# Order of the VectorE residual splits in the first shared-MLP group, with removal of unused semaphore names

A Trainium2 kernel in raw Bass, reviewed for correctness before it was run.

## The reference

~~~python
import numpy as np
import jax
import jax.numpy as jnp
def _softmax(x, axis=-1):
    return jax.nn.softmax(x, axis=axis)
def _gelu(x):
    return jax.nn.gelu(x, approximate=True)
def _silu(x):
    return jax.nn.silu(x)
def _sigmoid(x):
    return jax.nn.sigmoid(x)
def _layernorm(x, axis=-1, eps=1e-05):
    m = jnp.mean(x, axis=axis, keepdims=True)
    v = jnp.var(x, axis=axis, keepdims=True)
    return (x - m) / jnp.sqrt(v + eps)
def _scatter_add(tgt, idx, src, axis=0):
    return tgt.at[idx].add(src)
def _segment_sum(src, seg, n):
    return jax.ops.segment_sum(src, seg, n)
kernel_name = 'mk_cond_resid_d2_seqx_r8_5a7c06'
def setup_inputs(seed: int=0):
    np.random.seed(seed)
    _w = jnp.asarray
    def _rec_inputs():
        import jax
        import jax.numpy as jnp
        _rk = jax.random.key(seed)
        x = -0.0002071 + 1 * jax.random.normal(jax.random.fold_in(_rk, 1), (16, 128, 128), jnp.float32)
        _lenS = 128 - jax.random.randint(jax.random.fold_in(_rk, 7), (16,), 0, max(1, 128 // 4) + 1, jnp.int32)
        _lenS2 = 128 - jax.random.randint(jax.random.fold_in(_rk, 8), (16,), 0, max(1, 128 // 4) + 1, jnp.int32)
        cond_8 = jax.random.uniform(jax.random.fold_in(_rk, 11), (16, 8), jnp.float32, 0.0, 0.983423)
        return (x, cond_8)
    x, cond_8 = _rec_inputs()
    def _L0_cond_setup():
        import jax, jax.numpy as jnp
        import numpy as np
        R = 16
        ALPHA = 32.0
        SCALING = ALPHA / R
        key = jax.random.key(seed)
        ks = jax.random.split(key, 6)
        B, T, C, O, E = (16, 1500, 128, 128, 8)
        x = jax.random.normal(ks[0], (B, T, C), dtype=jnp.float32)
        w = jax.random.uniform(ks[1], (B, E), dtype=jnp.float32)
        W_base = jax.random.normal(ks[2], (O, C), dtype=jnp.float32) * 0.02
        b_base = jax.random.normal(ks[3], (O,), dtype=jnp.float32) * 0.02
        As = jax.random.normal(ks[4], (E, R, C), dtype=jnp.float32) * 0.02
        Bs = jax.random.normal(ks[5], (E, O, R), dtype=jnp.float32) * 0.02
        return {'x': x, 'w': w, 'W_base': W_base, 'b_base': b_base, 'As': As, 'Bs': Bs}
    _L0_cond_all = _L0_cond_setup()
    _L0_cond_in = {k: v for k, v in _L0_cond_all.items() if k in ('W_base', 'b_base', 'As', 'Bs')}
    del _L0_cond_all
    def _L1_cond_setup():
        import jax, jax.numpy as jnp
        import numpy as np
        TOP_K = 2
        NUM_MOE_LAYERS = 12
        def _gemma_mlp(x, gate_w, up_w, down_w):
            g = jnp.einsum('bsh,hi->bsi', x, gate_w)
            u = jnp.einsum('bsh,hi->bsi', x, up_w)
            return jnp.einsum('bsi,ih->bsh', jax.nn.gelu(g, approximate=True) * u, down_w)
        key = jax.random.key(seed)
        ks = jax.random.split(key, 8)
        B, S, H, I, E = (32, 32, 128, 512, 8)
        std = 0.02
        return {'x': jax.random.normal(ks[0], (B, S, H), jnp.float32), 'router_logits': jax.random.normal(ks[1], (B, E), jnp.float32), 'skill_gate': jax.random.normal(ks[2], (E, H, I), jnp.float32) * std, 'skill_up': jax.random.normal(ks[3], (E, H, I), jnp.float32) * std, 'skill_down': jax.random.normal(ks[4], (E, I, H), jnp.float32) * std, 'shared_gate': jax.random.normal(ks[5], (H, I), jnp.float32) * std, 'shared_up': jax.random.normal(ks[6], (H, I), jnp.float32) * std, 'shared_down': jax.random.normal(ks[7], (I, H), jnp.float32) * std}
    _L1_cond_all = _L1_cond_setup()
    _L1_cond_in = {k: v for k, v in _L1_cond_all.items() if k in ('skill_gate', 'skill_up', 'skill_down', 'shared_gate', 'shared_up', 'shared_down')}
    del _L1_cond_all
    return {'x': x, 'cond_8': cond_8, 'L0_cond_W_base': _L0_cond_in['W_base'], 'L0_cond_b_base': _L0_cond_in['b_base'], 'L0_cond_As': _L0_cond_in['As'], 'L0_cond_Bs': _L0_cond_in['Bs'], 'L1_cond_skill_gate': _L1_cond_in['skill_gate'], 'L1_cond_skill_up': _L1_cond_in['skill_up'], 'L1_cond_skill_down': _L1_cond_in['skill_down'], 'L1_cond_shared_gate': _L1_cond_in['shared_gate'], 'L1_cond_shared_up': _L1_cond_in['shared_up'], 'L1_cond_shared_down': _L1_cond_in['shared_down']}
def reference(x, cond_8, L0_cond_W_base, L0_cond_b_base, L0_cond_As, L0_cond_Bs, L1_cond_skill_gate, L1_cond_skill_up, L1_cond_skill_down, L1_cond_shared_gate, L1_cond_shared_up, L1_cond_shared_down):
    import jax
    import jax.numpy as jnp
    def _L0_cond_ref(x, w, W_base, b_base, As, Bs):
        import jax, jax.numpy as jnp
        import numpy as np
        R = 16
        ALPHA = 32.0
        SCALING = ALPHA / R
        out = jnp.einsum('btc,oc->bto', x, W_base) + b_base
        h = jnp.einsum('btc,erc->bter', x, As)
        lora = jnp.einsum('bter,eor,be->bto', h, Bs, w)
        return out + lora * SCALING
    def _L1_cond_ref(x, router_logits, skill_gate, skill_up, skill_down, shared_gate, shared_up, shared_down):
        import jax, jax.numpy as jnp
        import numpy as np
        TOP_K = 2
        NUM_MOE_LAYERS = 12
        def _gemma_mlp(x, gate_w, up_w, down_w):
            g = jnp.einsum('bsh,hi->bsi', x, gate_w)
            u = jnp.einsum('bsh,hi->bsi', x, up_w)
            return jnp.einsum('bsi,ih->bsh', jax.nn.gelu(g, approximate=True) * u, down_w)
        B = x.shape[0]
        E = skill_gate.shape[0]
        rw = jax.nn.softmax(router_logits.astype(jnp.float32), axis=-1)
        w, sel = jax.lax.top_k(rw, TOP_K)
        w = w / w.sum(axis=-1, keepdims=True)
        w = w.astype(x.dtype)
        scale = 1.0 / NUM_MOE_LAYERS
        w = scale * w + (1.0 - scale) * jax.lax.stop_gradient(w)
        dense_w = jnp.zeros((B, E), x.dtype).at[jnp.arange(B)[:, None], sel].add(w)
        def step(acc, params):
            g, u, d, we = params
            return (acc + we[:, None, None] * _gemma_mlp(x, g, u, d), None)
        out, _ = jax.lax.scan(step, jnp.zeros_like(x), (skill_gate, skill_up, skill_down, dense_w.T))
        out = out + _gemma_mlp(x, shared_gate, shared_up, shared_down)
        return out
    x = x + _L0_cond_ref(x, cond_8, L0_cond_W_base, L0_cond_b_base, L0_cond_As, L0_cond_Bs)
    x = x + _L1_cond_ref(x, cond_8, L1_cond_skill_gate, L1_cond_skill_up, L1_cond_skill_down, L1_cond_shared_gate, L1_cond_shared_up, L1_cond_shared_down)
    return x
_drawn_inputs = setup_inputs
def setup_inputs(seed=0):
    import zlib
    import numpy as np
    out = dict(_drawn_inputs(seed))
    spreads = {}
    factors = {'L0_cond_b_base': 2.833,
     'L1_cond_skill_gate': 6.454,
     'L1_cond_skill_up': 6.373,
     'L1_cond_skill_down': 6.376,
     'L1_cond_shared_gate': 4.61,
     'L1_cond_shared_up': 4.525,
     'L1_cond_shared_down': 4.518}
    for name, (base, spread) in spreads.items():
        noise = np.random.default_rng([zlib.crc32(name.encode()), seed]).standard_normal(out[name].shape)
        drawn = base * np.exp(spread * noise) if base else spread * noise
        out[name] = jnp.asarray(drawn.astype(out[name].dtype))
    for name, factor in factors.items():
        out[name] = (out[name] * factor).astype(out[name].dtype)
    return out
~~~

## The kernel before

This version passed the check below.

~~~python
from contextlib import ExitStack
import concourse.bass as bass
from concourse import mybir
F32 = mybir.dt.float32
F32R = mybir.dt.float32r
U32 = mybir.dt.uint32
I32 = mybir.dt.int32
ALU = mybir.AluOpType
ACT = mybir.ActivationFunctionType
LORA_SCALING = 2.0
GRAD_SCALE = 1.0 / 12.0
def lora_then_top2_moe(nc, x, cond, W_base, b_base, As, Bs, ex_gate, ex_up, ex_down,
                       sh_gate, sh_up, sh_down, out):
    B, S, H = x.shape
    E, _, I = ex_gate.shape
    R = As.shape[1]
    P = 128
    assert S == P and H == P and E * R == P and I == 512
    GB = I // S
    NG = B // GB
    NC = I // P
    WARM_UP = 5
    DN = NC * H
    GU = 4 * I
    G_HI, U_HI = 0, 2 * I
    with ExitStack() as ctx:
        def sb(name, shape, dt=F32):
            return ctx.enter_context(nc.sbuf_tensor(name, shape, dt))
        def sem(name):
            return ctx.enter_context(nc.semaphore(name))
        cond_sb = sb("cond_sb", [B, E])
        a_sb = sb("a_sb", [P, H])
        b_nat = sb("b_nat", [H, E, R])
        w_nat = sb("w_nat", [H, H])
        bias = sb("bias", [H, 1])
        ident = sb("ident", [P, P])
        ones = sb("ones", [B, P])
        zeros = sb("zeros", [P, P])
        bT = sb("bT", [P, H])
        wT = sb("wT", [H, H])
        cond_er = sb("cond_er", [B, E, R])
        lora_s = sb("lora_s", [P, B])
        top8 = sb("top8", [B, 8])
        top_idx = sb("top_idx", [B, 8], U32)
        top_idxf = sb("top_idxf", [B, 2])
        rt = sb("rt", [B, 32])
        rdiag = sb("rdiag", [B, 4, B])
        wgt = sb("wgt", [P, 2, B])
        eidx = sb("eidx", [1, 2 * B], I32)
        xn = sb("xn", [P, B, H])
        xT = sb("xT", [P, B, S])
        sB = sb("sB", [P, 2, GB, H])
        work = sb("work", [P, 4, I])
        x1s = sb("x1s", [P, B, 2, S], F32R)
        s1T = sb("s1T", [P, I])
        raw_sh = sb("raw_sh", [P, 2, I])
        raw_shd = sb("raw_shd", [P, NC, H])
        raw_ex = sb("raw_ex", [P, E, 2, I])
        wsh = sb("wsh", [P, GU], F32R)
        wshd = sb("wshd", [P, 2, NC, H], F32R)
        wex = sb("wex", [P, E * GU], F32R)
        wexd = sb("wexd", [P, E * DN])
        hT_hi = sb("hT_hi", [P, 2, I], F32R)
        hT_lo = sb("hT_lo", [P, 2, I], F32R)
        hT = sb("hT", [P, 2, I])
        xst = sb("xst", [P, 2, 2, S], F32R)
        def f32(ap):
            return ap.bitcast(F32)
        bank = [ctx.enter_context(nc.psum_tensor(f"bank{i}", [P, I], F32)) for i in range(8)]
        gate_ps = [bank[0], bank[2]]
        up_ps = [bank[1], bank[3]]
        ld_small = [sem(f"ld_{n}") for n in ("cond", "a", "b", "w", "bias")]
        ld_cond, ld_a, ld_b, ld_w, ld_bias = ld_small
        ld_x = [sem(f"ld_x{g}") for g in range(NG)]
        ld_sh_gate = sem("ld_sh_gate")
        ld_sh_up = sem("ld_sh_up")
        ld_sh_down = sem("ld_sh_down")
        ld_down = sem("ld_down")
        ld_ex = [sem("ld_ex_even"), sem("ld_ex_odd")]
        zeros_ready = sem("zeros_ready")
        consts = sem("consts")
        ident_zero = sem("ident_zero")
        rt_step = sem("rt_step")
        exp_done = sem("exp_done")
        gelu_table = sem("gelu_table")
        cond_er_ready = sem("cond_er_ready")
        setup_ps = sem("setup_ps")
        setup_sb = sem("setup_sb")
        sB_ready = sem("sB_ready")
        xT_ps = sem("xT_ps")
        xT_ready = sem("xT_ready")
        delta_ps = sem("delta_ps")
        weff_ready = sem("weff_ready")
        x1_ps = sem("x1_ps")
        x1_ready = sem("x1_ready")
        x1hi_ready = sem("x1hi_ready")
        x1lo_first = sem("x1lo_first")
        x1lo_later = sem("x1lo_later")
        sh_hi = sem("sh_hi")
        sh_lo = sem("sh_lo")
        sh_glo = sem("sh_glo")
        sh_dhi = sem("sh_dhi")
        sh_dlo = sem("sh_dlo")
        ex_hi = sem("ex_hi")
        ex_glo = sem("ex_glo")
        ex_ulo = sem("ex_ulo")
        gate_done = sem("gate_done")
        up_done = sem("up_done")
        gelu_done = sem("gelu_done")
        h_done = sem("h_done")
        hT_done = sem("hT_done")
        hT_ready = sem("hT_ready")
        hi_done = sem("hi_done")
        lo_done = sem("lo_done")
        down_done = sem("down_done")
        sum_done = sem("sum_done")
        sumT_done = sem("sumT_done")
        base_done = sem("base_done")
        xst_ready = sem("xst_ready")
        out_ready = sem("out_ready")
        st_out = sem("st_out")
        gelu_sb = [work[:, 0, :], work[:, 1, :]]
        h_sb = [work[:, 2, :], work[:, 3, :]]
        base = xT
        def x1_hi(g):
            return x1s[:, bass.ds(g * GB, GB), 0, :]
        def x1_lo(g):
            return x1s[:, bass.ds(g * GB, GB), 1, :]
        NU = NG * NC
        NE = 2 * B
        block = ctx.enter_context(nc.Block())
        @block.sync
        def _(sp):
            sp.dma_start(b_nat[:, :, :], Bs.rearrange("e o r -> o e r")).then_inc(ld_b, 16)
            sp.dma_start(xn[:, 0:GB, :], x[0:GB].rearrange("b s h -> s b h")).then_inc(ld_x[0], 16)
            sp.dma_start(w_nat[:, :], W_base).then_inc(ld_w, 16)
            def load_x(g):
                sp.dma_start(xn[:, g * GB:(g + 1) * GB, :],
                             x[g * GB:(g + 1) * GB].rearrange("b s h -> s b h")).then_inc(ld_x[g], 16)
            load_x(1)
            sp.dma_start(raw_sh[:, 0, :], sh_gate).then_inc(ld_sh_gate, 16)
            load_x(2)
            sp.dma_start(raw_sh[:, 1, :], sh_up).then_inc(ld_sh_up, 16)
            load_x(3)
            sp.dma_start(raw_shd[:, :, :], sh_down.rearrange("(c p) h -> p c h", p=P)).then_inc(ld_sh_down, 16)
            for e in range(E):
                if e >= 2:
                    sp.wait_ge(ld_ex[e % 2], 32 * (e // 2))
                sp.dma_start(raw_ex[:, e, 0, :], ex_gate[e]).then_inc(ld_ex[e % 2], 16)
                sp.dma_start(raw_ex[:, e, 1, :], ex_up[e]).then_inc(ld_ex[e % 2], 16)
            for half in range(2):
                e0 = half * E // 2
                sp.dma_start(wexd[:, e0 * DN:(e0 + E // 2) * DN].rearrange("p (n h) -> p n h", h=H),
                             ex_down[e0:e0 + E // 2].rearrange("e (c p) h -> p (e c) h", p=P)).then_inc(ld_down, 16)
            with sp.Fori(0, B) as b:
                sp.wait_ge(out_ready, b + 1)
                sp.dma_start(out[bass.ds(b, 1)].rearrange("b s h -> s (b h)"),
                             base[:, bass.ds(b, 1), :].rearrange("p b h -> p (b h)")).then_inc(st_out, 16)
            sp.wait_ge(st_out, 16 * B)
        @block.gpsimd
        def _(pool):
            pool.memset(ident[:, :], 0.0).then_inc(ident_zero, 1)
            pool.memset(ones[:, :], 1.0).then_inc(consts, 1)
            pool.wait_ge(ident_zero, 1)
            pool.affine_select(out=ident[:, :], in_=ident[:, :], compare_op=ALU.not_equal, fill=1.0,
                               base=0, pattern=[[-1, P]], channel_multiplier=1).then_inc(consts, 1)
            pool.wait_ge(sh_hi, 1)
            pool.tensor_tensor(wsh[:, I:2 * I], raw_sh[:, 0, :], f32(wsh[:, 0:I]), ALU.subtract).then_inc(sh_glo, 1)
            pool.wait_ge(ld_sh_down, 16)
            pool.tensor_copy(wshd[:, 0, :, :], raw_shd[:, :, :]).then_inc(sh_dhi, 1)
            pool.wait_ge(sh_dhi, 1)
            pool.tensor_tensor(wshd[:, 1, :, :], raw_shd[:, :, :], f32(wshd[:, 0, :, :]), ALU.subtract).then_inc(sh_dlo, 1)
            for g in range(1, NG):
                if g >= 2:
                    pool.wait_ge(x1_ready, g + 1)
                    pool.tensor_copy(x1_hi(g), xn[:, g * GB:(g + 1) * GB, :]).then_inc(x1hi_ready, 1)
                pool.wait_ge(x1hi_ready, g + 1)
                pool.tensor_tensor(x1_lo(g), xn[:, g * GB:(g + 1) * GB, :], f32(x1_hi(g)),
                                   ALU.subtract).then_inc(x1lo_later, 1)
            def stage(b, j):
                pool.tensor_copy(xst[:, j, :, :], f32(x1s[:, bass.ds(b, 1), :, :]).rearrange("p a v s -> p (a v) s")
                                 ).then_inc(xst_ready, 2)
            pool.wait_ge(x1lo_first, 1)
            pool.wait_ge(x1lo_later, NG - 1)
            for j in range(2):
                stage(j, j)
            with pool.Fori(0, E) as e:
                pool.wait_ge(ex_hi, 2 * e + 2)
                pool.tensor_tensor(wex[:, bass.ds(e * GU + U_HI + I, I)],
                                   raw_ex[:, bass.ds(e, 1), 1, :].rearrange("p a n -> p (a n)"),
                                   f32(wex[:, bass.ds(e * GU + U_HI, I)]), ALU.subtract).then_inc(ex_ulo, 1)
            with pool.Fori(1, B // 2) as i:
                for j in range(2):
                    pool.wait_ge(up_done, 4 * i + (NU + 2 * j - 2))
                    stage(2 * i + j, j)
        @block.scalar
        def _(act):
            act.dma_start(cond_sb[:, :], cond).then_inc(ld_cond, 16)
            act.dma_start(a_sb[:, :], As.rearrange("e r c -> (e r) c")).then_inc(ld_a, 16)
            act.dma_start(bias[:, :], b_base.rearrange("(o a) -> o a", a=1)).then_inc(ld_bias, 16)
            act.wait_ge(rt_step, 3)
            act.activation(rt[:, 8:16], top8[:, :], ACT.Exp, bias=rt[:, 0:1],
                           accum_out=rt[:, 1:2]).then_inc(exp_done, 1)
            def copy_xT(g):
                act.wait_ge(xT_ps, g + 1)
                act.copy(xT[:, g * GB:(g + 1) * GB, :], bank[4 + g][:, :].rearrange("p (b s) -> p b s", b=GB)
                         ).then_inc(xT_ready, 1)
            def split_x1_hi(g):
                act.wait_ge(x1_ready, g + 1)
                act.copy(x1_hi(g), xn[:, g * GB:(g + 1) * GB, :]).then_inc(x1hi_ready, 1)
            act.wait_ge(exp_done, 1)
            copy_xT(0)
            copy_xT(1)
            act.wait_ge(ld_sh_gate, 16)
            act.copy(wsh[:, 0:I], raw_sh[:, 0, :]).then_inc(sh_hi, 1)
            copy_xT(2)
            split_x1_hi(0)
            act.wait_ge(ld_sh_up, 16)
            act.copy(wsh[:, 2 * I:3 * I], raw_sh[:, 1, :]).then_inc(sh_hi, 1)
            copy_xT(3)
            split_x1_hi(1)
            act.activation(rt[:, 24:25], rt[:, 8:9], ACT.Gelu_apprx_tanh).then_inc(gelu_table, 1)
            def gelu(t, q):
                act.wait_ge(gate_done, t + 1)
                if not (isinstance(t, int) and t < 2):
                    act.wait_ge(h_done, t - 1)
                act.activation(gelu_sb[q], gate_ps[q][:, :], ACT.Gelu_apprx_tanh).then_inc(gelu_done, 1)
            def hi_shared(t, q):
                act.wait_ge(h_done, t + 1)
                if not (isinstance(t, int) and t < 2):
                    act.wait_ge(down_done, t - 1)
                act.copy(hT_hi[:, q, :], h_sb[q]).then_inc(hi_done, 1)
            def copy_hT(t, q):
                act.wait_ge(hT_done, t - (NU - 1))
                if not (isinstance(t, int) and t < NU + 2):
                    act.wait_ge(down_done, t - 1)
                act.copy(hT[:, q, :], bank[6 + q][:, :]).then_inc(hT_ready, 1)
            def split_hi(g, c):
                half = c % 2
                e = 2 * g + c // 2
                act.wait_ge(ld_ex[c // 2], 32 * g + 32)
                act.copy(wex[:, bass.ds(e * GU + half * U_HI, I)],
                         raw_ex[:, bass.ds(e, 1), half, :].rearrange("p a n -> p (a n)")).then_inc(ex_hi, 1)
            def base_copy(g):
                act.wait_ge(sumT_done, g + 1)
                act.copy(base[:, bass.ds(g * GB, GB), :],
                         bank[5][:, :].rearrange("p (b s) -> p b s", b=GB)).then_inc(base_done, 1)
            def shared_group(g):
                for c in range(NC):
                    t = NC * g + c
                    first = isinstance(g, int) and g == 0
                    if not first or c == 0:
                        split_hi(g, c)
                    if c == 1:
                        hi_shared(t - 1, 0)
                    gelu(t, c % 2)
                    if c > 1 or (c == 0 and not first):
                        hi_shared(t - 1, (c + 1) % 2)
                    if first and c > 0:
                        split_hi(g, c)
                    if c == 3 and not first:
                        base_copy(g - 1)
            shared_group(0)
            with act.Fori(1, NG) as g:
                shared_group(g)
            for n in range(4):
                gelu(NU + n, n % 2)
                if n == 0:
                    hi_shared(NU - 1, 1)
                else:
                    copy_hT(NU + n - 1, (n + 1) % 2)
                if n == 2:
                    base_copy(NG - 1)
            with act.Fori(4, NE - 3, 4) as n0:
                for n in range(4):
                    gelu(n0 + (NU + n), n % 2)
                    copy_hT(n0 + (NU + n - 1), (n + 1) % 2)
            copy_hT(NU + NE - 1, 1)
        @block.vector
        def _(dve):
            dve.memset(zeros[:, :], 0.0).then_inc(zeros_ready, 1)
            dve.wait_ge(ld_cond, 16)
            dve.tensor_scalar(cond_er[:, :, :], cond_sb[:, :].rearrange("b (e a) -> b e a", a=1).to_broadcast([B, E, R]),
                              LORA_SCALING, None, ALU.mult).then_inc(cond_er_ready, 1)
            dve.max(top8[:, :], cond_sb[:, :]).then_inc(rt_step, 1)
            dve.wait_ge(rt_step, 1)
            dve.max_index(top_idx[:, :], top8[:, :], cond_sb[:, :]).then_inc(rt_step, 1)
            dve.tensor_scalar(rt[:, 0:1], top8[:, 0:1], -1.0, None, ALU.mult).then_inc(rt_step, 1)
            def router_weights():
                dve.wait_ge(exp_done, 1)
                dve.reciprocal(rt[:, 2:3], rt[:, 1:2]).then_inc(rt_step, 1)
                dve.wait_ge(rt_step, 4)
                dve.tensor_scalar(rt[:, 16:18], rt[:, 8:10], rt[:, 2:3], None, ALU.mult).then_inc(rt_step, 1)
                dve.wait_ge(rt_step, 5)
                dve.tensor_tensor(rt[:, 3:4], rt[:, 16:17], rt[:, 17:18], ALU.add).then_inc(rt_step, 1)
                dve.wait_ge(rt_step, 6)
                dve.reciprocal(rt[:, 4:5], rt[:, 3:4]).then_inc(rt_step, 1)
                dve.wait_ge(rt_step, 7)
                dve.tensor_scalar(rt[:, 18:20], rt[:, 16:18], rt[:, 4:5], None, ALU.mult).then_inc(rt_step, 1)
                dve.wait_ge(rt_step, 8)
                dve.tensor_scalar(rt[:, 20:22], rt[:, 18:20], GRAD_SCALE, None, ALU.mult).then_inc(rt_step, 1)
                dve.wait_ge(rt_step, 9)
                dve.scalar_tensor_tensor(rt[:, 22:24], rt[:, 18:20], 1.0 - GRAD_SCALE, rt[:, 20:22],
                                         ALU.mult, ALU.add).then_inc(rt_step, 1)
                dve.tensor_copy(top_idxf[:, :], top_idx[:, 0:2]).then_inc(rt_step, 1)
            def router_diagonals():
                dve.wait_ge(consts, 2)
                dve.wait_ge(rt_step, 11)
                for k in range(2):
                    dve.tensor_scalar(rdiag[:, k, :], ident[0:B, 0:B], rt[:, 22 + k:23 + k], None,
                                      ALU.mult).then_inc(rt_step, 1)
                for k in range(2):
                    dve.tensor_scalar(rdiag[:, 2 + k, :], ident[0:B, 0:B], top_idxf[:, k:k + 1], float(DN),
                                      ALU.mult, ALU.mult).then_inc(rt_step, 1)
            def scale_B(g, bT=bT):
                if g >= 2:
                    dve.wait_ge(delta_ps, g - 1)
                dve.tensor_tensor(sB[:, g % 2, :, :],
                                  bT[:, :].rearrange("p (a o) -> p a o", a=1).to_broadcast([P, GB, H]),
                                  lora_s[:, g * GB:(g + 1) * GB].rearrange("p (b a) -> p b a", a=1)
                                  .to_broadcast([P, GB, H]), ALU.mult).then_inc(sB_ready, 1)
            def w_eff(g):
                dve.wait_ge(delta_ps, g + 1)
                dve.tensor_tensor(work[:, g, :].rearrange("p (b o) -> p b o", b=GB),
                                  bank[g][:, :].rearrange("p (b o) -> p b o", b=GB),
                                  wT[:, :].rearrange("p (a o) -> p a o", a=1).to_broadcast([P, GB, H]),
                                  ALU.add).then_inc(weff_ready, 1)
            def first_layer(g):
                dve.wait_ge(x1_ps, g + 1)
                dve.wait_ge(xT_ready, g + 1)
                dve.scalar_tensor_tensor(xn[:, g * GB:(g + 1) * GB, :],
                                         bank[4 + g][:, :].rearrange("p (b s) -> p b s", b=GB), bias[:, 0:1],
                                         xT[:, g * GB:(g + 1) * GB, :], ALU.add, ALU.add).then_inc(x1_ready, 1)
            dve.wait_ge(setup_ps, 1)
            dve.tensor_copy(lora_s[:, :], bank[5][:, 0:B]).then_inc(setup_sb, 1)
            dve.wait_ge(setup_ps, 2)
            dve.wait_ge(setup_sb, 1)
            scale_B(0, bank[7][:, 0:H])
            dve.tensor_copy(bT[:, :], bank[7][:, 0:H]).then_inc(setup_sb, 1)
            dve.wait_ge(setup_sb, 2)
            scale_B(1)
            dve.wait_ge(setup_ps, 3)
            dve.tensor_copy(wT[:, :], bank[6][:, 0:H]).then_inc(setup_sb, 1)
            router_weights()
            dve.wait_ge(setup_sb, 3)
            w_eff(0)
            scale_B(2)
            router_diagonals()
            w_eff(1)
            scale_B(3)
            dve.wait_ge(ld_bias, 16)
            first_layer(0)
            w_eff(2)
            dve.wait_ge(x1hi_ready, 1)
            dve.tensor_tensor(x1_lo(0), xn[:, 0:GB, :], f32(x1_hi(0)), ALU.subtract).then_inc(x1lo_first, 1)
            first_layer(1)
            w_eff(3)
            dve.wait_ge(sh_hi, 2)
            dve.tensor_tensor(wsh[:, 3 * I:4 * I], raw_sh[:, 1, :], f32(wsh[:, 2 * I:3 * I]),
                              ALU.subtract).then_inc(sh_lo, 1)
            first_layer(2)
            first_layer(3)
            dve.wait_ge(setup_ps, 4)
            dve.tensor_copy(wgt[:, :, :], bank[5][:, 0:2 * B].rearrange("p (k b) -> p k b", k=2)
                            ).then_inc(setup_sb, 1)
            dve.tensor_copy(eidx[:, :].rearrange("p (b k) -> p k b", k=2),
                            bank[5][0:1, 2 * B:4 * B].rearrange("p (k b) -> p k b", k=2)).then_inc(setup_sb, 1)
            def h_shared(t, q):
                dve.wait_ge(up_done, t + 1)
                dve.wait_ge(gelu_done, t + 1)
                if not (isinstance(t, int) and t < 2):
                    dve.wait_ge(lo_done, t - 1)
                dve.tensor_tensor(h_sb[q], up_ps[q][:, :], gelu_sb[q], ALU.mult).then_inc(h_done, 1)
            def h_expert(t, q, b, k):
                dve.wait_ge(up_done, t + 1)
                dve.wait_ge(gelu_done, t + 1)
                if isinstance(t, int) and t < NU + 2:
                    dve.wait_ge(lo_done, t - 1)
                dve.scalar_tensor_tensor(h_sb[q], up_ps[q][:, :], wgt[:, k, bass.ds(b, 1)], gelu_sb[q],
                                         ALU.mult, ALU.mult).then_inc(h_done, 1)
            def lo_shared(t, q):
                dve.wait_ge(hi_done, t + 1)
                if not (isinstance(t, int) and t < 2):
                    dve.wait_ge(down_done, t - 1)
                dve.tensor_tensor(hT_lo[:, q, :], h_sb[q], f32(hT_hi[:, q, :]), ALU.subtract).then_inc(lo_done, 1)
            def split_gate_lo(g, c):
                e = 2 * g + c // 2
                dve.wait_ge(ex_hi, NC * g + (c + 1))
                dve.tensor_tensor(wex[:, bass.ds(e * GU + I, I)],
                                  raw_ex[:, bass.ds(e, 1), 0, :].rearrange("p a n -> p (a n)"),
                                  f32(wex[:, bass.ds(e * GU, I)]), ALU.subtract).then_inc(ex_glo, 1)
            def sum_group(g):
                dve.wait_ge(down_done, NC * g + NC)
                if not (isinstance(g, int) and g == 0):
                    dve.wait_ge(sumT_done, g)
                dve.tensor_tensor(s1T[:, :].rearrange("p (b s) -> p b s", b=GB),
                                  bank[4][:, :].rearrange("p (b s) -> p b s", b=GB),
                                  xn[:, bass.ds(g * GB, GB), :], ALU.add).then_inc(sum_done, 1)
            def shared_group(g):
                for c in range(NC):
                    t = NC * g + c
                    first = isinstance(g, int) and g == 0
                    if c == 1:
                        lo_shared(t - 1, 0)
                    h_shared(t, c % 2)
                    if c > 1 or (c == 0 and not first):
                        lo_shared(t - 1, (c + 1) % 2)
                    if c == 1 and not first:
                        sum_group(g - 1)
                    if c == (0 if first else 1):
                        split_gate_lo(g, 0)
                    if c == 2:
                        split_gate_lo(g, 2)
            def result(b, j):
                of_b = base[:, bass.ds(b, 1), :].rearrange("p a h -> p (a h)")
                dve.wait_ge(down_done, 2 * b + (NU + 2))
                dve.tensor_tensor(of_b, bank[4 + j][:, 0:H], of_b, ALU.add).then_inc(out_ready, 1)
            shared_group(0)
            with dve.Fori(1, NG) as g:
                shared_group(g)
            dve.wait_ge(setup_sb, 5)
            for n in range(4):
                h_expert(NU + n, n % 2, n // 2, n % 2)
                if n == 0:
                    lo_shared(NU - 1, 1)
                if n == 1:
                    sum_group(NG - 1)
                if n == 3:
                    dve.wait_ge(base_done, NG)
                    result(0, 0)
            with dve.Fori(1, B // 2) as i:
                n0 = dve.snap(4 * i)
                for n in range(4):
                    h_expert(n0 + (NU + n), n % 2, 2 * i + n // 2, n % 2)
                    if n == 1:
                        result(2 * i - 1, 1)
                    if n == 3:
                        result(2 * i, 0)
            result(B - 1, 1)
        @block.tensor
        def _(pe):
            pe.wait_ge(zeros_ready, 1)
            for _ in range(WARM_UP):
                pe.matmul(bank[3][:, 0:P], zeros[:, :], zeros[:, :], start=True, stop=True)
            pe.wait_ge(consts, 2)
            pe.wait_ge(cond_er_ready, 1)
            pe.transpose(bank[5][:, 0:B], cond_er[:, :, :].rearrange("b e r -> b (e r)"), ident[0:B, 0:B]
                         ).then_inc(setup_ps, 1)
            pe.wait_ge(ld_b, 16)
            pe.transpose(bank[7][:, 0:H], b_nat[:, :, :].rearrange("o e r -> o (e r)"), ident[:, :]
                         ).then_inc(setup_ps, 1)
            def x_transposes(g):
                pe.wait_ge(ld_x[g], 16)
                for j in range(GB):
                    mm = pe.transpose(bank[4 + g][:, j * S:(j + 1) * S], xn[:, g * GB + j, :], ident[:, :])
                mm.then_inc(xT_ps, 1)
            def delta_w(g):
                pe.wait_ge(sB_ready, g + 1)
                pe.matmul(bank[g][:, :], a_sb[:, :], sB[:, g % 2, :, :].rearrange("p b o -> p (b o)"),
                          start=True, stop=True).then_inc(delta_ps, 1)
            def first_layer(g):
                pe.wait_ge(weff_ready, g + 1)
                pe.wait_ge(xT_ready, g + 1)
                for j in range(GB):
                    mm = pe.matmul(bank[4 + g][:, j * S:(j + 1) * S], work[:, g, j * H:(j + 1) * H],
                                   xT[:, g * GB + j, :], start=True, stop=True)
                mm.then_inc(x1_ps, 1)
            x_transposes(0)
            pe.wait_ge(ld_w, 16)
            pe.transpose(bank[6][:, 0:H], w_nat[:, :], ident[:, :]).then_inc(setup_ps, 1)
            pe.wait_ge(ld_a, 16)
            delta_w(0)
            pe.wait_ge(setup_sb, 3)
            x_transposes(1)
            delta_w(1)
            first_layer(0)
            delta_w(2)
            x_transposes(2)
            first_layer(1)
            delta_w(3)
            x_transposes(3)
            first_layer(2)
            pe.wait_ge(rt_step, 15)
            pe.wait_ge(x1_ready, 2)
            pe.matmul(bank[5][:, 0:4 * B], ones[:, :], rdiag[:, :, :].rearrange("p k b -> p (k b)"),
                      start=True, stop=True).then_inc(setup_ps, 1)
            first_layer(3)
            def gate_up_shared(g, c):
                q = c % 2
                t = NC * g + c
                if isinstance(t, int) and t < 2:
                    pe.wait_ge(weff_ready, 2 * t + 2)
                elif isinstance(t, int) and t < 4:
                    pe.wait_ge(h_done, t - 1)
                for first, ps, done in ((G_HI, gate_ps[q], gate_done), (U_HI, up_ps[q], up_done)):
                    w_hi = wsh[:, first + c * P:first + (c + 1) * P]
                    w_lo = wsh[:, first + I + c * P:first + I + (c + 1) * P]
                    pe.matmul(ps[:, :], w_hi, x1_hi(g), start=True, stop=False)
                    pe.matmul(ps[:, :], w_hi, x1_lo(g), start=False, stop=False)
                    pe.matmul(ps[:, :], w_lo, x1_hi(g), start=False, stop=True).then_inc(done, 1)
            def down_shared(g, c):
                q = c % 2
                pe.wait_ge(lo_done, NC * g + (c + 1))
                if c == 0:
                    if isinstance(g, int) and g == 0:
                        pe.wait_ge(x1_ready, 1)
                        pe.wait_ge(sh_dlo, 1)
                    else:
                        pe.wait_ge(sum_done, g)
                w_hi = wshd[:, 0, c, :]
                w_lo = wshd[:, 1, c, :]
                pe.matmul(bank[4][:, :], w_hi, hT_hi[:, q, :], start=(c == 0), stop=False)
                pe.matmul(bank[4][:, :], w_hi, hT_lo[:, q, :], start=False, stop=False)
                pe.matmul(bank[4][:, :], w_lo, hT_hi[:, q, :], start=False, stop=(c == NC - 1)
                          ).then_inc(down_done, 1)
            def sum_transposes(g):
                pe.wait_ge(sum_done, g + 1)
                if not (isinstance(g, int) and g == 0):
                    pe.wait_ge(base_done, g)
                for j in range(GB):
                    mm = pe.transpose(bank[5][:, j * H:(j + 1) * H], s1T[:, j * S:(j + 1) * S], ident[:, :])
                mm.then_inc(sumT_done, 1)
            def expert_of(n):
                return pe.value_load(eidx[0:1, bass.ds(n, 1)], min_val=0, max_val=(E - 1) * DN)
            expert = {}
            def shared_group(g):
                first = isinstance(g, int) and g == 0
                for c in range(NC):
                    gate_up_shared(g, c)
                    if c == 1 and first:
                        pe.wait_ge(setup_sb, 5)
                        for n in range(2):
                            expert[n] = expert_of(n)
                    if c >= 2:
                        down_shared(g, c - 2)
                    elif not first:
                        down_shared(g - 1, c + 2)
                    if c == 2 and not first:
                        sum_transposes(g - 1)
            def gate_up_expert(q, j, expert, first_unit):
                w0 = pe.snap(expert * (GU // DN))
                for first, ps, done in ((G_HI, gate_ps[q], gate_done), (U_HI, up_ps[q], up_done)):
                    if first_unit and first == U_HI:
                        pe.wait_ge(ex_ulo, E)
                    w_hi = wex[:, bass.ds(w0 + first, I)]
                    w_lo = wex[:, bass.ds(w0 + (first + I), I)]
                    pe.matmul(ps[:, :], xst[:, j, 0, :], w_hi, start=True, stop=False)
                    pe.matmul(ps[:, :], xst[:, j, 1, :], w_hi, start=False, stop=False)
                    pe.matmul(ps[:, :], xst[:, j, 0, :], w_lo, start=False, stop=True).then_inc(done, 1)
            def h_transposes(n, q):
                pe.wait_ge(h_done, n + (NU + 1))
                for c in range(NC):
                    mm = pe.transpose(bank[6 + q][:, c * P:(c + 1) * P], h_sb[q][:, c * P:(c + 1) * P], ident[:, :])
                mm.then_inc(hT_done, 1)
            def down_expert(n, q, k, j, expert):
                pe.wait_ge(hT_ready, n + 1)
                for c in range(NC):
                    mm = pe.matmul(bank[4 + j][:, 0:H], hT[:, q, c * P:(c + 1) * P],
                                   wexd[:, bass.ds(expert + c * H, H)],
                                   start=(k == 0 and c == 0), stop=(k == 1 and c == NC - 1))
                mm.then_inc(down_done, 1)
            pe.wait_ge(sh_glo, 1)
            pe.wait_ge(sh_lo, 1)
            pe.wait_ge(x1lo_first, 1)
            shared_group(0)
            with pe.Fori(1, NG) as g:
                pe.wait_ge(x1lo_later, g)
                shared_group(g)
            pe.wait_ge(ex_hi, 2 * E)
            pe.wait_ge(ex_glo, E)
            for n in range(4):
                if n % 2 == 0:
                    pe.wait_ge(xst_ready, n + 2)
                gate_up_expert(n % 2, n // 2, expert[n], n == 0)
                if n == 0:
                    down_shared(NG - 1, NC - 2)
                if n < 2:
                    expert[n + 2] = expert_of(n + 2)
                if n >= 1:
                    h_transposes(n - 1, (n + 1) % 2)
                if n == 1:
                    down_shared(NG - 1, NC - 1)
                if n == 2:
                    sum_transposes(NG - 1)
                if n == 2:
                    pe.wait_ge(ld_down, 32)
                if n >= 2:
                    down_expert(n - 2, n % 2, n % 2, 0, expert[n - 2])
            pe.wait_ge(base_done, NG)
            with pe.Fori(4, NE - 3, 4) as n0:
                expert = {}
                for n in range(4):
                    expert[n] = expert_of(n0 + n)
                    if n % 2 == 0:
                        pe.wait_ge(xst_ready, n0 + (n + 2))
                    gate_up_expert(n % 2, n // 2, expert[n], False)
                    if n < 2:
                        expert[n - 2] = expert_of(n0 + (n - 2))
                    h_transposes(n0 + (n - 1), (n + 1) % 2)
                    down_expert(n0 + (n - 2), n % 2, n % 2, (n // 2 + 1) % 2, expert[n - 2])
            expert = {n: expert_of(n) for n in (NE - 2, NE - 1)}
            h_transposes(NE - 1, 1)
            down_expert(NE - 2, 0, 0, 1, expert[NE - 2])
            down_expert(NE - 1, 1, 1, 1, expert[NE - 1])
_INS = ["x", "cond_8", "L0_cond_W_base", "L0_cond_b_base", "L0_cond_As", "L0_cond_Bs",
        "L1_cond_skill_gate", "L1_cond_skill_up", "L1_cond_skill_down",
        "L1_cond_shared_gate", "L1_cond_shared_up", "L1_cond_shared_down"]
_OUTS = [((16, 128, 128), "float32")]
def kernel(**inputs):
    import numpy as _np
    import concourse.bacc as _bacc
    from concourse import mybir as _mybir
    from concourse.bass_utils import run_bass_kernel_spmd as _run
    nc = _bacc.Bacc("TRN2", target_bir_lowering=False, num_devices=1)
    arrays, args = {}, []
    for name in _INS:
        a = _np.ascontiguousarray(inputs[name])
        arrays[f"in_{name}_dram"] = a
        args.append(nc.dram_tensor(f"in_{name}_dram", a.shape, _mybir.dt.from_np(a.dtype), kind="ExternalInput").ap())
    for i, (shape, dtype) in enumerate(_OUTS):
        dt = _mybir.dt.from_np(_np.dtype(dtype))
        args.append(nc.dram_tensor(f"out_{i}_dram", shape, dt, kind="ExternalOutput").ap())
    lora_then_top2_moe(nc, *args)
    r = _run(nc, [arrays], core_ids=[0])
    return r.results[0]["out_0_dram"]
~~~

## The change

The change tidies the semaphore declarations: it drops the list `ld_small`, and it drops `gelu_table`, which was raised once and never waited on. In the first shared-expert group, VectorE now computes the low half of unit 1's hidden tile before it multiplies gate and up for unit 2. That low half is ready sooner, so TensorE can start the second down projection earlier. Later groups keep their previous order.

~~~diff
--- before.py
+++ after.py
@@ -68,10 +68,9 @@
             return ap.bitcast(F32)
         bank = [ctx.enter_context(nc.psum_tensor(f"bank{i}", [P, I], F32)) for i in range(8)]
         gate_ps = [bank[0], bank[2]]
         up_ps = [bank[1], bank[3]]
-        ld_small = [sem(f"ld_{n}") for n in ("cond", "a", "b", "w", "bias")]
-        ld_cond, ld_a, ld_b, ld_w, ld_bias = ld_small
+        ld_cond, ld_a, ld_b, ld_w, ld_bias = [sem(f"ld_{n}") for n in ("cond", "a", "b", "w", "bias")]
         ld_x = [sem(f"ld_x{g}") for g in range(NG)]
         ld_sh_gate = sem("ld_sh_gate")
         ld_sh_up = sem("ld_sh_up")
         ld_sh_down = sem("ld_sh_down")
@@ -81,9 +80,8 @@
         consts = sem("consts")
         ident_zero = sem("ident_zero")
         rt_step = sem("rt_step")
         exp_done = sem("exp_done")
-        gelu_table = sem("gelu_table")
         cond_er_ready = sem("cond_er_ready")
         setup_ps = sem("setup_ps")
         setup_sb = sem("setup_sb")
         sB_ready = sem("sB_ready")
@@ -218,9 +216,9 @@
             act.wait_ge(ld_sh_up, 16)
             act.copy(wsh[:, 2 * I:3 * I], raw_sh[:, 1, :]).then_inc(sh_hi, 1)
             copy_xT(3)
             split_x1_hi(1)
-            act.activation(rt[:, 24:25], rt[:, 8:9], ACT.Gelu_apprx_tanh).then_inc(gelu_table, 1)
+            act.activation(rt[:, 24:25], rt[:, 8:9], ACT.Gelu_apprx_tanh)
             def gelu(t, q):
                 act.wait_ge(gate_done, t + 1)
                 if not (isinstance(t, int) and t < 2):
                     act.wait_ge(h_done, t - 1)
@@ -399,12 +397,13 @@
             def shared_group(g):
                 for c in range(NC):
                     t = NC * g + c
                     first = isinstance(g, int) and g == 0
-                    if c == 1:
-                        lo_shared(t - 1, 0)
+                    early = c == 1 or (first and c == 2)
+                    if early:
+                        lo_shared(t - 1, (c + 1) % 2)
                     h_shared(t, c % 2)
-                    if c > 1 or (c == 0 and not first):
+                    if not early and not (first and c == 0):
                         lo_shared(t - 1, (c + 1) % 2)
                     if c == 1 and not first:
                         sum_group(g - 1)
                     if c == (0 if first else 1):
~~~

## The check

The check is the build for the chip, then a run in the instruction-level simulator with its race detector on. The run must end, and the outputs must be finite and agree with the reference within bounds. The ways it can end:

A. it passes
B. a data race: two accesses to the same memory (SBUF, PSUM or DRAM) that nothing orders, a PSUM bank conflict among them
C. a semaphore race: a wait that different increments can meet, or an increment or clear that is not ordered with a wait and can change what the wait sees
D. deadlock or hang: instructions wait on each other for ever, whether the build finds the cycle, the simulator stops, or the run times out
E. NaN or inf turns up in an output or on the way
F. wrong values: finite, but they differ from the reference by more than the check allows
G. a read of memory that was never written or still holds another tile's data, or an access out of bounds
H. the build refuses the kernel: no space, an operand or instruction that the hardware rules do not allow, or a check of the builder such as low-precision accumulation
I. the chip stops the program with an error

## The review, before the run

**What changes.** In DVE `shared_group(0)` the order at c == 2 was `h_shared(2, 0)` then `lo_shared(1, 1)`. It is now `lo_shared(1, 1)` then `h_shared(2, 0)`. For register `g`, `first` is False and the emitted order is unchanged: lo after h at c = 0, 2, 3, and lo before h at c = 1.

**Deadlock.** `lo_shared(1, 1)` waits for `hi_done` >= 2, from ACT's `hi_shared(1, 1)`. ACT runs `gelu(2, 0)` before that, which needs `gate_done` >= 3 and `h_done` >= 1. PE's `gate_up_shared(0, 2)` needs only `h_done` >= 1. No step needs `h_shared(2)`, so there is no cycle.

**h_sb, hT_hi, hT_lo, gelu_sb.** `h_shared(2, 0)` overwrites `h_sb[0]` after `lo_done` >= 1, which covers both readers of unit 0. `h_shared(3, 1)` waits for `lo_done` >= 2. `gelu(t)` waits for `h_done` >= t - 1. `hi_shared(2)` and `lo_shared(2)` wait for `down_done` >= 1. All are safe.

**up_ps and gate_ps: least trusted.** PE's `gate_up_shared` waits explicitly only for integer `t` (`elif isinstance(t, int) and t < 4: pe.wait_ge(h_done, t - 1)`). Inside `pe.Fori(1, NG)` `t` is a register expression and no wait is emitted. Unit t reuses the banks of unit t - 2, so `h_shared(t - 2)` must have finished reading. That ordering is borrowed from the preceding `down_shared`, which waits for `lo(t - 3)`. It covers `h(t - 2)` only when DVE issues `h(t - 2)` before `lo(t - 3)`.

Checking each unit in the loop:
- c = 0, g >= 2: the last wait is `lo_done` >= 4g - 2. `lo(4g - 3)` is issued at c = 2 of a later group, after `h(4g - 2)`. Safe.
- c = 1: `down_shared(g - 1, 2)` waits for `lo(4g - 2)`, issued after `h(4g - 1)`. Safe.
- c = 2: `down_shared(g - 1, 3)` waits for `lo(4g - 1)`, issued after `h(4g)`. Safe.
- c = 3: `lo(4g)` is early and proves nothing about `h(4g + 1)`. However, `sum_transposes(g - 1)` waits for `sum_done` >= g, and DVE issues `sum_group(g - 1)` after `h(4g + 1)`. Safe.
- c = 0, g = 1 (t = 4): the last waits are `h_done` >= 2 in `gate_up_shared(0, 3)`, `lo_done` >= 2 in `down_shared(0, 1)`, and `x1lo_later` >= 1.

For t = 4, `lo_done` reaches 2 at `lo_shared(1, 1)`, which now precedes `h_shared(2, 0)`. `h_done` >= 2 covers only units 0 and 1. `x1lo_later` comes from Pool, whose chain never touches `h_shared(2)`. A per-engine `Fori` gives no barrier.

So the unit-4 up matmul, `start=True` into `up_ps[0]` = `bank[1]`, has no ordering against `h_shared(2, 0)` reading the same `bank[1]`. The old order supplied exactly this edge, and no replacement wait was added. The Trainium skill's PSUM page says a TensorE write and a VectorE read of one bank and quadrant must be semaphore-guarded.

The gate bank is still covered: `lo_done` 2 follows `hi_done` 2, and ACT issues `hi_shared(1)` after `gelu(2)`.

**Would timing hide it?** After `lo_shared(1)`, DVE can start `h_shared(2)` at once. PE still has three down matmuls and three gate matmuls before the first up matmul. Values would probably come out right, but a detector working on ordering rather than elapsed time reports the pair.

**Other edits.** The five load semaphores keep their names and order. The Gelu warm-up activation writes `rt[:, 24:25]`, which nothing else touches. It reads `rt[:, 8:9]` after `act.wait_ge(exp_done, 1)`. Dropping its unused increment is harmless.

**Counts and numerics.** `lo_done`, `h_done` and `hi_done` still get one increment per unit from one engine each. Arithmetic, shapes and dtypes are unchanged.

Chances: A 8%, B 85%, C 2%, D 1%, E 0.5%, F 2%, G 0.5%, H 0.5%, I 0.5%.

Forecast: B

## The result

The version failed with a data race.

~~~text
PsumBankConflict: PSUM bank conflict (core 0): PE WRITE(bank1) and the earlier DVE READ(bank1) both use PSUM bank 1, partitions 0-31, and nothing orders them: the earlier instruction is DVE instruction #42 and engine PE is only synchronized with DVE instructions through #41. Two engines may not access one 2048-byte PSUM bank within the same 32-partition quadrant at the same time, reads included and whether or not their bytes overlap (here partitions 0-127 on DVE and 0-127 on PE): the bank is one single-ported RAM per partition and the hardware does not arbitrate. On trn2 the NEFF runs to completion and NRT reports TRAINIUM_NC_ERROR_TYPE_PSUM_COLLISION (NRT_EXEC_COMPLETED_WITH_ERR, code 1004), a colliding read can return corrupted data and a colliding Activation or DVE write is mostly dropped; measured for every pairing of a PE write, an Activation read or write and a DVE read or write in one block, clean across quadrants and across banks. Order the two with a semaphore wait, or put them on different banks. (neuron-cc's scheduler fences such pairs, in a pass concourse does not run; Tile serializes the accesses to each PSUM bank.)
Prior Instruction I-540 : DVE TensorTensor wait:S[lo_done]>=1 out=[dt.float32@work_set+1024:[[2048, 128], [1, 512]]] in=[dt.float32@bank1_set:[[512, 128], [1, 512]], dt.float32@work_set:[[2048, 128], [1, 512]]] op=AluOpType.mult  update:S[h_done]++1
Current Instruction I-918 :  PE Matmult out=[dt.float32@bank1_set:[[512, 128], [1, 512]]] in=[dt.float32r@x1s_set:R[PE_tmp_907][[4096, 128], [256, 4], [1, 128]], dt.float32r@wsh_set+1024:[[2048, 128], [1, 128]]] start_tensor_calc=True stop_tensor_calc=False tile_size=(128, 128) tile_position=(0, 0) 
~~~

## The repair

A later version passed the same check. Against the failing version:

~~~diff
--- before.py
+++ after.py
@@ -398,11 +398,10 @@
                 for c in range(NC):
                     t = NC * g + c
                     first = isinstance(g, int) and g == 0
-                    early = c == 1 or (first and c == 2)
-                    if early:
-                        lo_shared(t - 1, (c + 1) % 2)
+                    if c == 1:
+                        lo_shared(t - 1, 0)
                     h_shared(t, c % 2)
-                    if not early and not (first and c == 0):
+                    if c > 1 or (c == 0 and not first):
                         lo_shared(t - 1, (c + 1) % 2)
                     if c == 1 and not first:
                         sum_group(g - 1)
~~~

## Why

**The fault.** In the first shared group the failing version runs `lo_shared(1, 1)` before `h_shared(2, 0)`. The cause is `early = c == 1 or (first and c == 2)`. The move removes the only edge that kept TensorE's unit 4 from writing `bank[1]` while VectorE's unit 2 may still be reading it.

**Why TensorE needed that edge.** Units alternate between two sets of PSUM banks, with `up_ps = [bank[1], bank[3]]`, so unit 4 reuses `bank[1]` from unit 2. `gate_up_shared` states its wait only for integer units: `elif isinstance(t, int) and t < 4:` and then `pe.wait_ge(h_done, t - 1)`. Inside `with pe.Fori(1, NG) as g:` the unit number is a register expression, so no wait is emitted. The protection comes from waits that TensorE made earlier for other reasons.

**Counting to unit 4 (loop trip g = 1, c = 0).** Before its gate and up matmuls, TensorE has these relevant waits:
- `gate_up_shared(0, 3)` waited for `h_done` >= 2, which covers units 0 and 1.
- `down_shared(0, 1)` waited for `lo_done` >= 2, which is met by `lo_shared(1, 1)`.
- `pe.wait_ge(x1lo_later, g)` waits on a GpSimd chain that never depends on `h_shared(2, 0)`.

In the old order `lo_shared(1, 1)` followed `h_shared(2, 0)` in VectorE's stream. `lo_done` = 2 therefore also showed that unit 2's read of `bank[1]` was over. In the new order it covers VectorE's stream only up to and including `lo_shared(1, 1)`.

**Matching the message.** The earlier instruction has `wait:S[lo_done]>=1`, reads `bank1_set` and writes `work_set+1024`, which is `work[:, 2, :]`, or `h_sb[0]`. In `h_shared` the wait is `dve.wait_ge(lo_done, t - 1)`, so t = 2.

Counting VectorE's data instructions from its first memset puts `h_shared(0, 0)` at 37, `split_gate_lo(0, 0)` at 38, `lo_shared(0, 0)` at 39, `h_shared(1, 1)` at 40, `lo_shared(1, 1)` at 41 and `h_shared(2, 0)` at 42. The tool says DVE instruction #42 is unordered and TensorE is synchronized through #41, which is the swapped pair.

The later instruction reads `x1s_set` at a register offset, so it is in the loop body. Its weights start at `wsh_set+1024`, which is `U_HI` with c = 0, and it starts an accumulation. It is the first up matmul at c = 0. The first trip is the one where the count above leaves #42 uncovered.

The gate bank escapes: `lo_shared(1, 1)` waits for `hi_done` >= 2, and ScalarE issues `hi_shared(1, 1)` after `gelu(2, 0)`.

**The repair.** It removes `early` and restores `if c == 1:` before `h_shared` and `if c > 1 or (c == 0 and not first):` after it. `lo_shared(1, 1)` follows `h_shared(2, 0)` again, so the existing wait for `lo_done` >= 2 covers the read. This is a real ordering edge, so it cures the race.

The repair leaves the removal of `ld_small` and of `gelu_table` in place and the version passes, so those edits had no part in the failure.

**A different repair, not run.** The early order could be kept by adding an explicit TensorE wait for `h_done` >= 3 before the first loop trip's unit-4 matmuls. That would state the dependency instead of borrowing it.

**Not settled.** The message shows missing order. It does not show that the two accesses overlapped in time, or that any value was wrong.

## On a chip

It could do harm: the PSUM page of the Trainium skill says that a TensorE write and a VectorE read of one bank and quadrant at once raise a collision error, and that the read can return wrong data. Whether they would meet is not shown; after the `lo_done` wait TensorE still has three down and three gate matmuls to issue, so timing may often keep them apart, but no line in the code enforces it.

## The review in hindsight

The review named the cause and the letter. The deciding step was to notice that `gate_up_shared` emits no wait for register units, and to ask what each borrowed wait proves: "It covers `h(t - 2)` only when DVE issues `h(t - 2)` before `lo(t - 3)`." It then checked all four positions in the loop and treated the first trip separately, because that trip borrows from the changed first group.

It also closed the look-alike at c = 3, where `lo(4g)` is early but `sum_transposes(g - 1)` supplies the order through `sum_group(g - 1)`. The bank, the two instructions and the missing edge it predicted are the ones in the message. Its remark that values would probably come out right was marked as a likelihood and remains untested.

## What to carry to other kernels

When two instructions on one engine are swapped, list every wait elsewhere that is met by either one, and ask what else that wait was covering through program order. A semaphore value proves nothing about work that its engine issues after the increment, so moving an increment earlier can drop protection that no line states. Look first at code that emits waits only for constant indices, such as `isinstance(t, int)`, and count the first loop trip separately from the later ones.
